# A change to a kernel

A Trainium2 kernel in raw Bass. Each change is traced through the code before it is run; then its result is given, and at the end why.

## The inputs

From the reference program:

~~~python
kernel_name = 'mk_xattn_ffn_d2_seqx_r4_5df01b'
~~~

The reference program's inputs, by name, type and shape:

~~~text
x: float32 [2, 1024, 256]
ctx_1024: float32 [2, 154, 256]
mask_SxS2_fk1: float32 [1024, 154]
L0_xattn_Wq: float32 [256, 256]
L0_xattn_bq: float32 [256]
L0_xattn_Wk: float32 [256, 256]
L0_xattn_bk: float32 [256]
L0_xattn_Wv: float32 [256, 256]
L0_xattn_bv: float32 [256]
L0_ffn_w_router: float32 [16, 256]
L0_ffn_gate_up_proj: float32 [16, 256, 1024]
L0_ffn_down_proj: float32 [16, 512, 256]
L0_ffn_w_gate: float32 [512, 256]
L0_ffn_w_up: float32 [512, 256]
L0_ffn_w_down: float32 [256, 512]
L1_xattn_fm_w: float32 [16, 16]
L1_xattn_fm_b: float32 [16]
L1_xattn_fc_w: float32 [256, 512]
L1_xattn_fc_b: float32 [256]
L1_ffn_centroids: float32 [64, 256]
L1_ffn_expert_biases: float32 [64]
L1_ffn_Ws_up: float32 [256, 128]
L1_ffn_Ws_down: float32 [128, 256]
L1_ffn_W_up: float32 [64, 256, 128]
L1_ffn_W_down: float32 [64, 128, 256]
~~~

## The kernel

This version passes the check below. Parts that the changes do not touch are left out, as marked.

~~~python
import math
from contextlib import ExitStack
import concourse.bass as bass
from concourse import mybir
F32 = mybir.dt.float32
F16 = mybir.dt.float16
I32 = mybir.dt.int32
U32 = mybir.dt.uint32
ALU = mybir.AluOpType
ACT = mybir.ActivationFunctionType
X_AXIS = mybir.AxisListType.X
P = 128
BANK = 512
LN_EPS = 1e-5
MASKED = -1000000000.0
def build(nc, x, ctxT, mask, WqT, bq, Wk, bk, Wv, bv, w_routerT, gate_up, down, w_gateT, w_upT, w_downT,
          fm_wT, fm_b, fc_wT, fc_b, centroidsT, expert_biases, Ws_up, Ws_down, W_up, W_down, out):
    TOK, D = x.shape
    NB, _, S2 = ctxT.shape
    NT = TOK // P
    TPB = NT // NB
    KC = D // P
    SL = S2 - P
    QS = float(D) ** -0.5
    E0, _, F2 = gate_up.shape
    F0 = F2 // 2
    FC0 = F0 // P
    E1, _, F1 = W_up.shape
    TOP1 = 8
    HD = fm_b.shape[0]
    NH = D // HD
# ... lines 32 to 38 stand in the diff
    RING = 8
    GROUPS0, GROUPS1 = NX0 // RING, NX1 // RING
    scaled0 = nc.dram_tensor("scaled0", [TOK, D], F32).ap()
    routed0 = nc.dram_tensor("routed0", [NX0 * P, D], F32).ap()
    XW = D + 2 * E1
    PAY = 4
    SUMS = 8
    QROWS = P + TOK
# ... lines 47 to 52 left out
    with ctx:
        def sb(name, shape, dt=F32):
            return ctx.enter_context(nc.sbuf_tensor(name, shape, dt))
        sems = {}
        STEPS = {}
        for shared, names in (
            ("attention0_psum", ("xn1T_ps", "s0_ps", "p0T_ps", "attn0_ps")),
            ("ffn0_psum", ("lg0_ps", "gate0_ps", "rank0_ps", "up0_ps", "ffn0_ps")),
            ("attention0_sbuf", ("xn1T", "p0", "p0T")),
            ("ffn0_sbuf", ("sg0", "th0")),
            ("softmax0_steps", ("s0", "nm0", "rinv0")),
            ("norm2_steps", ("x1", "stats2", "mv2", "var2", "xn2")),
# ... lines 65 to 71 stand in the diff
            ("router1_steps", ("hs1", "biased", "best1", "rep1", "sel1", "sig_d1", "place1", "sig1")),
            ("weights1_steps", ("w_exp1", "w_sig", "w_sel", "w_sum", "w_sume", "w_inv")),
            ("keys1_steps", ("key1", "sel_sum1", "slots1", "slot1")),
            ("places1_psum", ("count1_ps", "end1_ps", "expert1_ps", "row1_ps")),
            ("places1_steps", ("count1", "ntiles1", "tiles1", "start1", "began1", "active1", "origin1", "first1", "shift1",
                               "row1", "row_of1", "expert_of1")),
            ("gates1_steps", ("idx_y", "w_col")),
            ("route_psum", ("count_ps", "base_ps", "end_ps", "row_ps")),
# ... lines 80 to 88 left out
        for i, (name, loads) in enumerate((("ctx_in", NB + 6), ("mask_in", 1), ("ffn0_in", 4), ("small1_in", 6))):
# ... lines 90 to 92 left out
        for name, before in (("x1T_ps", "x0T_ps"), ("x1T", "x0T"), ("up1_ps", "eg0_ps"), ("h1", "sg0x"), ("h1T_ps", "eu0_ps"), ("h1T", "e0T"),
                             ("dn1_ps", "dn0"), ("y1_1", "y0")):
            LATER[name] = (before, NX0)
        def S(name):
            name = STEPS[name][0] if name in STEPS else name
            name = LATER[name][0] if name in LATER else name
            if name not in sems:
                sems[name] = ctx.enter_context(nc.semaphore(name))
            return sems[name]
        def nth(name, n):
            if name in LATER:
                return n + LATER[name][1]
            if name not in STEPS:
                return n
            _, step, steps = STEPS[name]
            return n * steps + (step - steps)
        def some(n):
            return not (isinstance(n, int) and n <= 0)
        X = sb("X", [P, NT, D])
        ident = sb("ident", [P, P])
# ... lines 113 to 153 left out
        region0 = sb("region0", [E1, 1])
        place0 = sb("place0", [P, NT])
        row_of = sb("row_of", [1, NX1], I32)
        w_col = sb("w_col", [P, AHEAD])
        idx_y = sb("idx_y", [P, AHEAD], I32)
        dump_at = sb("dump_at", [P, RING])
        pads = sb("pads", [P, XW])
        idx8 = sb("idx8", [P, 2, RING], I32)
# ... lines 162 to 168 stand in the diff
        best_i = sb("best_i", [P, 8], U32)
        rsum = sb("rsum", [P, 1])
        rinv = sb("rinv", [P, 1])
        nm0 = sb("nm0", [P, 1])
        sg_e = sb("sg_e", [P, E1])
        sg_d = sb("sg_d", [P, E1])
        wsum = sb("wsum", [P, 2])
        nmax2 = sb("nmax2", [P, 2, HG])
        R = sb("R", [P, E1 * KC * P + E1 * D])
        Q = sb("Q", [P, 11264])
        def carver(region, at=0):
            where = [at]
# ... lines 181 to 201 left out
        cT = r(NB, KC, S2)
        cL = r(NB, KC, SL * HG)
        wk, wq, wv = r(KC, D), r(KC, D), r(KC, D)
        bkc, bqc, bvb = r(KC), r(KC), r(D)
        kT = r(NB, KC, S2)
        qk = r(NB, KC, S2)
        bqk = r(NB, S2)
        v0 = r(NB, 2, D)
        msk = r(TPB, S2)
        xn1, xn1T, s0, p0, p0T = r(D), r(KC, P), r(S2), r(2, P), r(2, P)
# ... lines 212 to 215 left out
        key0 = r(NT, E0)
        head_at = r(HG, SL)
        one_lo0 = r(4 * P // 2).bitcast(F16).rearrange("p (k n) -> p k n", k=4)
        one_hi0 = r(4 * NX0 // 2).bitcast(F16).rearrange("p (k n) -> p k n", k=4)
        NUP = E1 * KC * F1
        w_up1 = R[:, 0:NUP].rearrange("p (e c f) -> p e c f", e=E1, c=KC)
        w_dn1 = R[:, NUP:NUP + E1 * D].rearrange("p (e d) -> p e d", e=E1)
        LATE = 24
# ... lines 224 to 234 stand in the diff
        xn4T = q(KC, P)
        pay = q(PAY, XW)
        q = carver(Q)
        g1, y1 = q(RING, XW), q(RING, D)
        x1T, h1, h1T = q(2, KC, P), q(4, F1), q(4, P)
        active1, began1, row_at = q(NX1), q(NX1), q(NX1)
        sums1 = R[:, 0:SUMS * TOP1 * D].rearrange("p (n k d) -> p n k d", n=SUMS, k=TOP1)
        PS = ctx.enter_context(nc.psum_tensor("PS", [P, 8, BANK], F32))
        def bank(b):
            return PS[:, b, :]
# ... lines 245 to 264 left out
        def _(sp):
            for b in range(NB):
                sp.dma_start(cT[:, b], chunks(ctxT[b])).then_inc(S("ctx_in"), 16)
            for dst, src in ((wk, Wk), (wq, WqT), (wv, Wv)):
                sp.dma_start(dst, chunks(src)).then_inc(S("ctx_in"), 16)
# ... lines 270 to 273 left out
            for dst, src in ((wr, w_routerT), (wg, w_gateT), (wu, w_upT), (wd, w_downT)):
                sp.dma_start(dst, chunks(src)).then_inc(S("ffn0_in"), 16)
            for dst, src in ((fcw, fc_wT), (wsu, Ws_up), (cen, centroidsT)):
                sp.dma_start(dst, chunks(src)).then_inc(S("small1_in"), 16)
# ... lines 278 to 281 left out
            for h in range(P // HD):
                dst = fm2[HD * h:HD * h + HD, h // HG, FD * (h % HG):FD * (h % HG) + HD]
# ... lines 284 to 287 left out
            for t in range(NT):
                sp.wait_ge(S("xs0"), nth("xs0", t + 1))
                sp.dma_start(scaled0[t * P:(t + 1) * P, :], xs0).then_inc(S("xs0_stored"), 16)
                at = slice(t * E1 // NT, (t + 1) * E1 // NT)
                sp.dma_start(queue1_pads[:, at], pads[:, :].unsqueeze(1).broadcast_to([P, E1 // NT, XW])).then_inc(S("pads_in"), 16)
# ... lines 293 to 330 left out
            for j in range(NX1):
                if j % RING == 0:
                    _, at = nc.values_load_multi_w_load_instructions(row_of[0:1, j:j + RING], engines=(sp.engine,), min_val=0, max_val=E1 * QROWS - P,
                                                                     skip_runtime_bounds_check_because="the row names whole tiles of the regions alone")
# ... lines 335 to 338 left out
                sp.dma_start(g1[:, k, :], queue1[bass.ds(at[k], P), :]).then_inc(S(f"x1_in{k}"), 16)
# ... lines 340 to 369 left out
        def route_vector(dve, key, one_lo, one_hi, E, NX, per, L):
# ... lines 371 to 374 left out
            dve.tensor_scalar(small[0:E, 0:NT], step128[0:E, :], tiles_of[0:E, 0:1], 0.0, ALU.is_lt, ALU.add,
                              accum_out=tiles_of[0:E, 1:2]).then_inc(S("ntiles"), 1)
            dve.wait_ge(S("ntiles"), nth("ntiles", L + 1))
            dve.tensor_copy(tiles16[0:E, 0:1], tiles_of[0:E, 1:2]).then_inc(S("tiles"), 1)
            dve.tensor_scalar(tiles16[0:E, 1:1 + P], ones16[0:E, :], tiles_of[0:E, 1:2], None, ALU.mult).then_inc(S("tiles"), 1)
            dve.wait_ge(S("base_ps"), nth("base_ps", L + 1))
            dve.tensor_scalar(base[:, 0:E], bank(1)[:, 0:E], float(P), 1.0, ALU.mult, ALU.add).then_inc(S("base"), 1)
# ... lines 382 to 386 left out
            dve.tensor_tensor(key, rank[:, :, 0:E], base[:, 0:E].unsqueeze(1).broadcast_to([P, NT, E]), ALU.add).then_inc(S("key_all"), 1)
            dve.wait_ge(S("key_all"), nth("key_all", L + 1))
            dve.tensor_tensor(key, key, sel[:, :, 0:E], ALU.mult).then_inc(S("key"), 1)
# ... lines 390 to 404 left out
            dve.tensor_scalar(slot_lo[:, 0:n], slot_hi[:, 0:n], -float(P), -1.0, ALU.mult, ALU.add).then_inc(S("lo_"), 1)
# ... lines 406 to 408 left out
            def pair4(i, t=None):
                for k in range(4):
# ... lines 411 to 416 left out
                    dve.tensor_scalar(one_hi[:, k, 0:NX], iota16[:, 0:NX], slot_hi[:, bass.ts(m, 1)], tok, ALU.is_equal, ALU.mult).then_inc(S("one_hi"), 1)
# ... lines 418 to 432 left out
        def _(pe):
            pe.wait_ge(S("ctx_in"), 16 * (NB + 6))
            for b in range(NB):
                for m in range(KC):
                    for c in range(KC):
                        i = pe.matmul(bank(2 * b + m)[:, 0:S2], wk[:, c, m * P:(m + 1) * P], cT[:, b, c, :], start=(c == 0), stop=(c == KC - 1))
                    i.then_inc(S("kT_ps"), 1)
            for b in range(NB):
                pe.wait_ge(S("kT"), KC * (b + 1))
                for m in range(KC):
                    for c in range(KC):
                        i = pe.matmul(bank(4 + 2 * b + m)[:, 0:S2], wq[:, c, m * P:(m + 1) * P], kT[:, b, c, :], start=(c == 0), stop=(c == KC - 1))
                    i.then_inc(S("qk_ps"), 1)
            for b in range(NB):
                for c in range(KC):
                    i = pe.matmul(bank(b)[0:1, 0:S2], bqc[:, c:c + 1], kT[:, b, c, :], start=(c == 0), stop=(c == KC - 1))
                i.then_inc(S("bqk_ps"), 1)
            for b in range(NB):
# ... lines 451 to 453 left out
            pe.wait_ge(S("qk"), NB * KC)
            for b in range(NB):
                for c in range(KC):
                    i = pe.matmul(bank(4 + b)[0:SL, 0:D], cT[:, b, c, P:S2], wv[:, c, :], start=(c == 0), stop=(c == KC - 1))
                i.then_inc(S("v_ps"), 1)
            def xn1_T(u):
# ... lines 460 to 462 left out
                for c in range(KC):
                    i = pe.transpose(bank(0)[:, c * P:(c + 1) * P], xn1[:, c * P:(c + 1) * P], ident[:, :])
                i.then_inc(S("xn1T_ps"), 1)
            def scores0(u, b):
# ... lines 467 to 469 left out
                for c in range(KC):
                    pe.matmul(bank(1)[:, 0:S2], xn1T[:, c, :], qk[:, b, c, :], start=(c == 0), stop=False)
                pe.matmul(bank(1)[:, 0:S2], ones_row[:, :], bqk[0:1, b, :], start=False, stop=True).then_inc(S("s0_ps"), 1)
            def probs0_T(u):
# ... lines 474 to 476 left out
                for c in range(2):
                    i = pe.transpose(bank(2)[:, c * P:(c + 1) * P], p0[:, c, :], ident[:, :])
# ... lines 479 to 486 left out
            def xn2_T(u):
# ... lines 488 to 490 left out
                for c in range(KC):
                    i = pe.transpose(bank(4)[:, c * P:(c + 1) * P], xn2[:, c * P:(c + 1) * P], ident[:, :])
# ... lines 493 to 513 left out
            def down0(t, half):
                if half == 0:
                    pe.wait_ge(S("h0"), nth("h0", t + 1))
                    pe.wait_ge(S("rank0"), nth("rank0", t + 1))
                for f in range(half * FC0 // 2, (half + 1) * FC0 // 2):
                    i = pe.matmul(bank(7)[:, 0:D], h0[:, f, :], wd[:, f, :], start=(f == 0), stop=(f == FC0 - 1))
                if half == 1:
                    i.then_inc(S("ffn0_ps"), 1)
            pe.wait_ge(S("v0"), 2 * NB)
            pe.wait_ge(S("bqk"), NB)
# ... lines 524 to 551 left out
            ffn_and_next(TPB - 2, 0, NB - 1)
            with pe.Fori(TPB - 1, NT - 2, 1) as t:
                ffn_and_next(t, NB - 1, NB - 1)
            ffn_and_next(NT - 2, NB - 1, 0, 1)
# ... lines 556 to 560 left out
            pe.wait_ge(S("cL"), NB * KC)
            pe.wait_ge(S("fmc"), 1)
            def context_features(b):
                if some(b):
                    pe.wait_ge(S("kbd"), NG * HG * b)
                for g in range(NG):
                    i = pe.matmul(bank(5 + g // 2)[:, (g % 2) * S2:(g % 2 + 1) * S2], fm2[:, g % 2, :], cT[:, b, g // 2, :], start=True, stop=True)
                i.then_inc(S("kf_ps"), 1)
                if some(b):
                    pe.wait_ge(S("vb"), b)
# ... lines 571 to 574 left out
                if some(b):
                    pe.wait_ge(S("vl"), b)
                pe.wait_ge(S("base"), 1)
                for g in range(NG):
                    pe.matmul(bank(1)[0:SL * HG, g * P:(g + 1) * P], cL[:, b, g // 2, :], fm2[:, g % 2, :], start=True, stop=False)
                    i = pe.matmul(bank(1)[0:SL * HG, g * P:(g + 1) * P], ones_row[:, 0:SL * HG], fmr[0:1, :], start=False, stop=True)
# ... lines 581 to 584 left out
            def x0_T(n, k):
# ... lines 586 to 590 left out
                for c in range(KC):
                    i = pe.transpose(bank(4 + p)[:, c * P:(c + 1) * P], g0[:, k, c * P:(c + 1) * P], ident[:, :])
                i.then_inc(S("x0T_ps"), 1)
            def gate_up0(n, k):
# ... lines 595 to 600 left out
                for half in range(2):
                    for f in range(FC0):
                        for c in range(KC):
                            at = half * F0 + f * P
                            i = pe.matmul(bank(2 * half + p)[:, f * P:(f + 1) * P], expert_w[k % WB][0][:, c, at:at + P], x0T[:, p, c, :], start=(c == 0), stop=(c == KC - 1))
                    i.then_inc(S("eg0_ps" if half == 0 else "eu0_ps"), 1)
# ... lines 607 to 628 left out
            pe.wait_ge(S("kbd"), NB * NG * HG)
            pe.wait_ge(S("vb"), NB)
            pe.wait_ge(S("vl"), NB)
# ... lines 632 to 636 left out
            def xn3_T(u):
                pe.wait_ge(S("xn3"), nth("xn3", u + 1))
                if u >= 2:
                    pe.wait_ge(S("leftT"), NG * (u - 1))
                elif u == 1:
                    pe.wait_ge(S("qf"), 1)
                for c in range(KC):
                    i = pe.transpose(bank(5)[:, c * P:(c + 1) * P], xn3[:, c * P:(c + 1) * P], ident[:, :])
                i.then_inc(S("xn3T_ps"), 1)
            def features(u):
                pe.wait_ge(S("xn3T"), u + 1)
                if u >= 1:
                    pe.wait_ge(S("leftT"), NG * (u - 1) + 1)
# ... lines 650 to 652 left out
            def scores1(t, g):
# ... lines 654 to 656 left out
                if some(NG * t + g - 1):
                    pe.wait_ge(S("prob"), NG * t + g - 1)
                for h in (0, 2, 1, 3):
                    own = slice(P // 2 * (h // 2), P // 2 * (h // 2) + P // 2)
                    i = pe.matmul(bank(s + h // 2)[:, (h % 2) * S2:(h % 2 + 1) * S2], qf[own, t % 2, g, :], kbd[own, b, HG * g + h, :], start=True, stop=True)
                i.then_inc(S("s1_ps"), 1)
            def probs1_T(t, g):
                p = g % 2
                n = NG * t + g
                pe.wait_ge(S("prob"), n + 1)
                if n:
                    pe.wait_ge(S("probT"), n)
                for h in range(HG):
                    i = pe.transpose(bank(4)[:, h * P:(h + 1) * P], prob[:, p].rearrange("p (k h) -> p h k", h=HG)[:, h, 0:P], ident[:, :])
                i.then_inc(S("probT_ps"), 1)
                if n:
                    pe.wait_ge(S("leftT"), n)
                if g == 0 and t + 1 < NT:
                    pe.wait_ge(S("xn3T"), t + 2)
                if g == 1 and t + 1 < NT:
                    pe.wait_ge(S("qf"), t + 2)
                pe.transpose(bank(5)[0:SL * HG, 0:P], prob[:, p, P * HG:S2 * HG], ident[:, :]).then_inc(S("leftT_ps"), 1)
            def attend1(t, g):
                p = g % 2
                b = t // TPB
# ... lines 682 to 704 stand in the diff
            def xn4_T(t):
                pe.wait_ge(S("xn4"), nth("xn4", t + 1))
                for c in range(KC):
                    i = pe.transpose(bank(7)[:, c * P:(c + 1) * P], xn4(t)[:, c * P:(c + 1) * P], ident[:, :])
                i.then_inc(S("xn4T_ps"), 1)
            def logits1(t):
                pe.wait_ge(S("xn4T"), t + 1)
                for c in range(KC):
# ... lines 713 to 715 left out
                i.then_inc(S("lg1_ps"), 1)
            def shared1(t):
                pe.wait_ge(S("sel1"), nth("sel1", t + 1))
                pe.wait_ge(S("aff"), t + 1)
                pe.matmul(bank(7)[:, 0:D], hs1T, wsd, start=True, stop=True).then_inc(S("ffn1_ps"), 1)
            def ranks1(t):
                if some(t):
                    pe.wait_ge(S("sel_sum1"), nth("sel_sum1", t))
                pe.matmul(bank(7)[:, D:D + E1], tri[:, :], row(sel, t), start=True, stop=False)
                pe.matmul(bank(7)[:, D:D + E1], ones16[:, :], sel_sum[:, :], start=False, stop=False)
# ... lines 726 to 731 stand in the diff
                    ranks1(t - 2)
# ... lines 733 to 740 stand in the diff
                    project(t - 1)
                attend1(t, 1)
                probs1_T(t, 2)
                if t + 1 < NT:
                    scores1(t + 1, 0)
                attend1(t, 2)
                if t >= 1:
                    xn4_T(t - 1)
                probs1_T(t, 3)
# ... lines 750 to 754 left out
                if t + 2 < NT:
                    xn3_T(t + 2)
            xn3_T(0)
            features(0)
            xn3_T(1)
            scores1(0, 0)
            scores1(0, 1)
            pe.wait_ge(S("consts1"), 1)
# ... lines 763 to 771 stand in the diff
            shared1(t)
            ranks1(t)
            pe.wait_ge(S("sel_total"), 2)
            pe.matmul(bank(0)[0:E1, 0:1], sel_sum[:, 0:E1], ones16[:, 0:1], start=True, stop=True).then_inc(S("count1_ps"), 1)
            pe.wait_ge(S("tiles1"), nth("tiles1", 1))
            pe.matmul(bank(1)[0:E1, 0:1], triinc[0:E1, 0:E1], tiles16[0:E1, 0:1], start=True, stop=True).then_inc(S("end1_ps"), 1)
            pe.wait_ge(S("active1"), nth("active1", 1))
            pe.matmul(bank(2)[:, 0:NX1], expert_rep[:, :], active1[0:E1, :], start=True, stop=True).then_inc(S("expert1_ps"), 1)
            pe.wait_ge(S("shift1"), nth("shift1", 1))
            pe.matmul(bank(0)[0:1, 0:NX1], tiles_of[0:E1, 3:4], active1[0:E1, :], start=True, stop=True).then_inc(S("row1_ps"), 1)
            def x1_T(j):
                k = j % RING
                pe.wait_ge(S(f"x1_in{k}"), nth(f"x1_in{k}", 16 * (j // RING + 1)))
                for c in range(KC):
                    i = pe.transpose(bank(j % 2)[:, c * P:(c + 1) * P], g1[:, k, c * P:(c + 1) * P], ident[:, :])
                i.then_inc(S("x1T_ps"), 1)
            def experts(at):
                _, e = nc.values_load_multi_w_load_instructions(expert_of[0:1, at:at + 4], engines=(pe.engine,), min_val=0, max_val=E1 - 1,
# ... lines 790 to 799 left out
            def h1_T(j):
# ... lines 801 to 803 left out
                pe.transpose(bank(4 + j % 2)[:, 0:P], h1[:, j % 4, :], ident[:, :]).then_inc(S("h1T_ps"), 1)
# ... lines 805 to 826 left out
        def _(act):
# ... lines 828 to 830 left out
            for b in range(NB):
                for m in range(KC):
                    act.wait_ge(S("qk_ps"), KC * b + m + 1)
                    act.activation(qk[:, b, m, :], bank(4 + 2 * b + m)[:, 0:S2], ACT.Copy, scale=QS).then_inc(S("qk"), 1)
            for b in range(NB):
                act.wait_ge(S("bqk_ps"), b + 1)
                act.activation(bqk[0:1, b, :], bank(b)[0:1, 0:S2], ACT.Copy, scale=QS).then_inc(S("bqk"), 1)
            def xn1_T(u):
# ... lines 839 to 841 left out
                act.activation(xn1T.rearrange("p c n -> p (c n)"), bank(0)[:, 0:D], ACT.Copy).then_inc(S("xn1T"), 1)
            def probs0(u):
# ... lines 844 to 848 left out
                act.activation(p0.rearrange("p c n -> p (c n)")[:, 0:S2], s0, ACT.Exp, bias=nm0[:, :], accum_out=rsum[:, :]).then_inc(S("p0"), 1)
            def probs0_T(u):
# ... lines 851 to 853 left out
                act.activation(p0T.rearrange("p c n -> p (c n)"), bank(2)[:, 0:2 * P], ACT.Copy).then_inc(S("p0T"), 1)
            def xn2_T(u):
# ... lines 856 to 858 left out
                act.activation(xn2T.rearrange("p c n -> p (c n)"), bank(4)[:, 0:D], ACT.Copy).then_inc(S("xn2T"), 1)
            def score0(t):
# ... lines 861 to 863 left out
                act.activation(sg_e[:, 0:1], best[:, 0:1], ACT.Exp, scale=-1.0).then_inc(S("sg0"), 1)
# ... lines 865 to 886 left out
            with act.Fori(1, NT - 2, 1) as t:
                ffn_and_next(t)
            ffn_and_next(NT - 2, 1)
            ffn_and_next(NT - 1, 0)
            act.wait_ge(S("fmc_ps"), 1)
            act.activation(fmc, bank(5)[:, 0:1], ACT.Copy).then_inc(S("fmc"), 1)
            act.wait_ge(S("fmc"), 1)
# ... lines 894 to 900 stand in the diff
                    for h in range(HG):
                        rows = slice(FD * h, FD * h + FD)
                        act.activation(kbd[rows, b, HG * g + h, :], bank(5 + g // 2)[rows, (g % 2) * S2:(g % 2 + 1) * S2], ACT.Exp,
                                       bias=fmk[rows, :]).then_inc(S("kbd"), 1)
                act.wait_ge(S("vf_ps"), b + 1)
                act.activation(vb[:, b, :, 0:FD], bank(7).rearrange("p (h f) -> p h f", h=NH), ACT.Exp).then_inc(S("vb"), 1)
                act.wait_ge(S("vl_ps"), b + 1)
                act.activation(vl[0:SL * HG, b, :, 0:FD], bank(1)[0:SL * HG, :].rearrange("p (h f) -> p h f", h=NH), ACT.Exp).then_inc(S("vl"), 1)
            def x0_T(n, k):
# ... lines 910 to 913 left out
                act.activation(x0T[:, k % 2].rearrange("p c n -> p (c n)"), bank(4 + k % 2)[:, 0:D], ACT.Copy).then_inc(S("x0T"), 1)
# ... lines 915 to 929 left out
            def xn3_T(u):
# ... lines 931 to 933 left out
                act.activation(xn3T.rearrange("p c n -> p (c n)"), bank(5)[:, 0:D], ACT.Copy).then_inc(S("xn3T"), 1)
            def features(u):
                act.wait_ge(S("qf_ps"), nth("qf_ps", u + 1))
                if u >= 2:
                    act.wait_ge(S("s1_ps"), NG * (u - 1))
                act.activation(qf[:, u % 2].rearrange("p g n -> p (g n)"), bank(5), ACT.Exp, bias=fmc).then_inc(S("qf"), 1)
            def probs1(t, g):
                act.wait_ge(S("nmax"), NG * t + g + 1)
                if some(NG * t + g - 1):
# ... lines 943 to 949 stand in the diff
                if some(NG * t + g - 1):
                    act.wait_ge(S("o_ps"), NG * t + g - 1)
                act.activation(leftT[0:SL * HG, g % 2], bank(5)[0:SL * HG, 0:P], ACT.Copy).then_inc(S("leftT"), 1)
# ... lines 953 to 963 stand in the diff
                    act.wait_ge(S("hs1"), nth("hs1", t))
                act.activation(th1, bank(7)[:, E1:E1 + P], ACT.Tanh, scale=0.5).then_inc(S("th1"), 1)
                act.activation(row(weight, t), bank(7)[:, 0:E1], ACT.Exp, scale=-1.0).then_inc(S("aff"), 1)
            def attention1(t):
# ... lines 968 to 978 stand in the diff
                if t + 1 < NT:
                    probs1(t + 1, 0)
                if t >= 1:
                    xn4_T(t - 1)
                probs1_T(t, 3)
                if t >= 1:
                    logits1(t - 1)
                if t + 1 < NT:
                    probs1(t + 1, 1)
            xn3_T(0)
            features(0)
            probs1(0, 0)
# ... lines 991 to 997 stand in the diff
                act.wait_ge(S("x1T_ps"), nth("x1T_ps", j + 1))
                act.activation(x1T[:, j % 2].rearrange("p c n -> p (c n)"), bank(j % 2)[:, 0:D], ACT.Copy).then_inc(S("x1T"), 1)
            def silu1(j):
                act.wait_ge(S("up1_ps"), nth("up1_ps", j + 1))
                if j >= 4:
                    act.wait_ge(S("h1T_ps"), nth("h1T_ps", j - 3))
                act.activation(h1[:, j % 4, :], bank(2 + j % 2)[:, 0:F1], ACT.Silu).then_inc(S("h1"), 1)
            def out_x1(j):
# ... lines 1006 to 1010 left out
                act.activation(y1[:, k], bank(6 + j % 2)[:, 0:D], ACT.Copy, scale=w_col[:, j % AHEAD:j % AHEAD + 1]).then_inc(S("y1_0"), 1)
# ... lines 1012 to 1024 left out
        def _(dve):
# ... lines 1026 to 1042 left out
            dve.wait_ge(S("ctx_in"), 16 * (NB + 6))
            for b in range(NB):
                for m in range(KC):
                    dve.wait_ge(S("kT_ps"), KC * b + m + 1)
                    dve.tensor_scalar(kT[:, b, m, :], bank(2 * b + m)[:, 0:S2], bkc[:, m:m + 1], None, ALU.add).then_inc(S("kT"), 1)
            for b in range(NB):
                dve.wait_ge(S("v_ps"), b + 1)
                dve.tensor_tensor(v0[:, b, 0, :], bank(2 + b)[:, 0:D], bvb, ALU.add).then_inc(S("v0"), 1)
            for b in range(NB):
                dve.wait_ge(S("v_ps"), NB + b + 1)
                dve.tensor_tensor(v0[0:SL, b, 1, :], bank(4 + b)[0:SL, 0:D], bvb[0:SL, :], ALU.add).then_inc(S("v0"), 1)
            dve.wait_ge(S("rstd1"), 1)
            dve.wait_ge(S("mask_in"), 16)
            def norm1(u):
                if some(u):
                    dve.wait_ge(S("xn1T_ps"), nth("xn1T_ps", u))
                dve.tensor_scalar(xn1, row(X, u), row(mv_all, u)[:, 0:1], rstd_all[:, bass.ts(u, 1)], ALU.subtract, ALU.mult).then_inc(S("xn1"), 1)
            def softmax0(u, m):
# ... lines 1061 to 1063 left out
                dve.scalar_tensor_tensor(s0, row(msk, m), MASKED, bank(1)[:, 0:S2], ALU.mult, ALU.add).then_inc(S("s0"), 1)
                dve.wait_ge(S("s0"), nth("s0", u + 1))
                dve.tensor_reduce(nm0[:, :], s0, X_AXIS, ALU.max, negate=True).then_inc(S("nm0"), 1)
            def residual1(u):
                dve.wait_ge(S("p0"), nth("p0", u + 1))
                dve.reciprocal(rinv[:, :], rsum[:, :]).then_inc(S("rinv0"), 1)
                dve.wait_ge(S("attn0_ps"), nth("attn0_ps", u + 1))
                dve.wait_ge(S("rinv0"), nth("rinv0", u + 1))
                dve.scalar_tensor_tensor(row(X, u), bank(3)[:, 0:D], rinv[:, :], row(X, u), ALU.mult, ALU.add).then_inc(S("x1"), 1)
# ... lines 1073 to 1082 left out
            def norm_apply(t, name, dst):
                dve.wait_ge(S("rstd" + name), t + 1)
                dve.tensor_scalar(dst, row(X, t), mv[:, 0:1], rstd[:, :], ALU.subtract, ALU.mult).then_inc(S("xn" + name), 1)
# ... lines 1086 to 1089 left out
            def router0(t):
# ... lines 1091 to 1109 left out
                dve.reciprocal(sg_d[:, 1:2], sg_d[:, 0:1]).then_inc(S("score0"), 1)
# ... lines 1111 to 1113 left out
                dve.tensor_scalar(xs0, xn2, sg_d[:, 1:2], None, ALU.mult).then_inc(S("xs0"), 1)
# ... lines 1115 to 1118 left out
            def gated0(t):
                dve.wait_ge(S("th0"), nth("th0", t + 1))
                dve.scalar_tensor_tensor(a0, th0, 1.0, bank(5), ALU.add, ALU.mult).then_inc(S("ha0"), 1)
            def hidden0(t):
# ... lines 1123 to 1126 left out
                dve.scalar_tensor_tensor(h0.rearrange("p c n -> p (c n)"), a0, 0.5, bank(6), ALU.mult, ALU.mult).then_inc(S("h0"), 1)
# ... lines 1128 to 1163 left out
            for a in range(2):
                i = dve.tensor_scalar(fmv[:, a, :, 1, :], fmv[:, a, :, 0, :], -1.0, None, ALU.mult)
            fmrv = fmr[0:1, :].rearrange("p (h s e) -> p h s e", s=2, e=HD)
            dve.tensor_scalar(fmrv[:, :, 1, :], fmrv[:, :, 1, :], -1.0, None, ALU.mult).then_inc(S("fm_row"), 1)
            for b in range(NB):
                for c in range(KC):
                    dst = cL[:, b, c, :].rearrange("p (k h) -> p k h", h=HG)
                    dve.tensor_copy(dst, cT[:, b, c, P:S2].unsqueeze(2).broadcast_to([P, SL, HG])).then_inc(S("cL"), 1)
            route_vector(dve, key0, one_lo0, one_hi0, E0, NX0, 1, 0)
            dve.wait_ge(S("kbd"), NB * NG * HG)
            dve.wait_ge(S("vb"), NB)
            for b in range(NB):
                dve.wait_ge(S("vl"), b + 1)
                for h in range(HG):
                    dve.wait_ge(S("head_of"), 1)
                    own = vl[0:SL * HG, b, :, :].rearrange("p (g h) v -> p g h v", h=HG)[:, :, h, :]
                    dve.tensor_scalar(own, own, head_of[0:SL * HG, h:h + 1], None, ALU.mult).then_inc(S("vl_own"), 1)
            dve.wait_ge(S("vl_own"), NB * HG)
            dve.sem_inc(S("setup1_done"), 1)
            def hidden_x0(n, k):
# ... lines 1184 to 1189 left out
                dve.tensor_tensor(e0T[:, p].rearrange("p c n -> p (c n)"), sg0[:, p], bank(2 + p), ALU.mult).then_inc(S("e0T"), 1)
# ... lines 1191 to 1217 left out
            def softmax1(t, g):
                dve.wait_ge(S("s1_ps"), NG * t + g + 1)
                if some(NG * t + g - 1):
                    dve.wait_ge(S("prob"), NG * t + g - 1)
                src = PS[:, 2 * (g % 2):2 * (g % 2) + 2, 0:2 * S2].rearrange("p b (h k) -> p b h k", h=2)
                dve.tensor_reduce(nmax2[:, g % 2, :].rearrange("p (b h) -> p b h", b=2), src, X_AXIS, ALU.max, negate=True).then_inc(S("nmax"), 1)
            def probs1_T(t, g):
                dve.wait_ge(S("probT_ps"), NG * t + g + 1)
# ... lines 1226 to 1243 stand in the diff
                dve.tensor_tensor(row(X, t), row(X, t), bank(7)[:, 0:D], ALU.add).then_inc(S("x3"), 1)
                dve.wait_ge(S("x3"), nth("x3", t + 1))
                dve.sem_inc(S("waited_dve"), 1)
                dve.bn_stats(stats4[:, :], row(X, t)).then_inc(S("stats4"), 1)
                dve.wait_ge(S("stats4"), nth("stats4", t + 1))
                dve.sem_inc(S("waited_dve"), 1)
                dve.bn_aggr(mv4[:, :], stats4[:, :]).then_inc(S("mv4"), 1)
                dve.wait_ge(S("mv4"), nth("mv4", t + 1))
                dve.tensor_scalar(var4[:, :], mv4[:, 1:2], LN_EPS, None, ALU.add).then_inc(S("var4"), 1)
            def norm4(t):
# ... lines 1254 to 1256 left out
                dve.tensor_scalar(xn4(t), row(X, t), mv4[:, 0:1], rstd4[:, :], ALU.subtract, ALU.mult).then_inc(S("xn4"), 1)
            def router1(t):
                dve.wait_ge(S("lg1_ps"), nth("lg1_ps", t + 1))
                dve.wait_ge(S("th1"), t + 1)
                dve.wait_ge(S("aff"), t + 1)
                if some(t):
                    dve.wait_ge(S("ffn1_ps"), nth("ffn1_ps", t))
                dve.scalar_tensor_tensor(hs1T, th1, 1.0, bank(7)[:, E1:E1 + P], ALU.add, ALU.mult).then_inc(S("hs1"), 1)
# ... lines 1265 to 1277 left out
                dve.wait_ge(S("sel1"), nth("sel1", t + 1))
                dve.tensor_tensor_scan(pay[:, s, D + E1:XW].bitcast(I32), row(sel, t), row(sel, t), place0[:, t:t + 1], ALU.add, ALU.max).then_inc(S("place1"), 1)
                dve.wait_ge(S("sig_d1"), nth("sig_d1", t + 1))
                dve.reciprocal(pay[:, s, D:D + E1], pay[:, s, D:D + E1]).then_inc(S("sig1"), 1)
            def back_end1(t):
                dve.wait_ge(S("rank1_ps"), nth("rank1_ps", t + 1))
                dve.scalar_tensor_tensor(row(X, t), bank(7)[:, 0:D], 0.5, row(X, t), ALU.mult, ALU.add).then_inc(S("x3s"), 1)
# ... lines 1285 to 1315 stand in the diff
                    norm3(t + 2)
                if t >= 1:
                    router1(t - 1)
            dve.wait_ge(S("small1_in"), 16 * 6)
            dve.memset(sel_sum[:, :], 0.0).then_inc(S("sums_zeroed"), 1)
            dve.wait_ge(S("sums_zeroed"), 1)
            residual2(0)
            norm3(0)
            residual2(1)
            norm3(1)
            softmax1(0, 0)
# ... lines 1327 to 1339 stand in the diff
            dve.sem_inc(S("sel_total"), 1)
            def step(name):
                dve.wait_ge(S(name), nth(name, 1))
            count, ntiles, start, shift, origin, first = (tiles_of[0:E1, i:i + 1] for i in range(6))
            step("count1_ps")
            dve.tensor_copy(count, bank(0)[0:E1, 0:1]).then_inc(S("count1"), 1)
            step("count1")
            dve.tensor_scalar(small[0:E1, 0:NT], step128[0:E1, :], count, 0.0, ALU.is_lt, ALU.add, accum_out=ntiles).then_inc(S("ntiles1"), 1)
# ... lines 1348 to 1354 left out
            dve.scalar_tensor_tensor(active1[0:E1, :], iota16[0:E1, :], bank(1)[0:E1, 0:1], began1[0:E1, :], ALU.is_lt, ALU.mult).then_inc(S("active1"), 1)
            dve.tensor_tensor(origin, region0[:, :], count, ALU.add).then_inc(S("origin1"), 1)
            step("origin1")
            dve.scalar_tensor_tensor(first, bank(1)[0:E1, 0:1], -float(P), origin, ALU.mult, ALU.add).then_inc(S("first1"), 1)
# ... lines 1359 to 1368 left out
            dve.reciprocal(weight[:, :, :], weight[:, :, :]).then_inc(S("w_sig"), 1)
            dve.wait_ge(S("w_sig"), nth("w_sig", 1))
            dve.tensor_tensor(weight[:, :, :], weight[:, :, :], sel[:, :, :], ALU.mult).then_inc(S("w_sel"), 1)
# ... lines 1372 to 1376 left out
            dve.reciprocal(rstd_all[:, :], rstd_all[:, :]).then_inc(S("w_inv"), 1)
# ... lines 1378 to 1390 left out
            def out_x1(j):
# ... lines 1392 to 1396 left out
                dve.tensor_scalar(y1[:, k], bank(6 + j % 2)[:, 0:D], w_col[:, j % AHEAD:j % AHEAD + 1], None, ALU.mult).then_inc(S("y1_1"), 1)
# ... lines 1398 to 1407 left out
            for t in range(NT):
# ... lines 1409 to 1413 left out
                dve.scalar_tensor_tensor(X[:, t, :], part[:, 0], rstd_all[:, t:t + 1], X[:, t, :], ALU.mult, ALU.add).then_inc(S("final"), 1)
        @block.gpsimd
        def _(pool):
            pool.memset(ident[:, :], 0.0).then_inc(S("pool_const"), 1)
# ... lines 1418 to 1421 left out
            pool.affine_select(out=head_at, in_=head_at, compare_op=ALU.not_equal, fill=1.0, base=0, pattern=[[-1, HG], [-HG, SL]], channel_multiplier=1).then_inc(S("pool_const"), 1)
            pool.affine_select(out=ident[:, :], in_=ident[:, :], compare_op=ALU.not_equal, fill=1.0, base=0, pattern=[[-1, P]], channel_multiplier=1).then_inc(S("pool_const"), 1)
# ... lines 1424 to 1434 left out
            pool.iota(place0[:, :], pattern=[[P * TOP1, NT]], base=DUMPS - 1, channel_multiplier=TOP1, allow_small_or_imprecise_dtypes=True).then_inc(S("pool_const1"), 1)
            pool.iota(expert_rep[:, :], pattern=[[0, P]], base=0, channel_multiplier=1, allow_small_or_imprecise_dtypes=True).then_inc(S("pool_const1"), 1)
            pool.iota(region0[:, :], pattern=[[0, 1]], base=0, channel_multiplier=QROWS, allow_small_or_imprecise_dtypes=True).then_inc(S("pool_const1"), 1)
            pool.wait_ge(S("keys_const"), 2)
            pool.memset(key_l[0:1, :], float(QROWS)).then_inc(S("pool_const1"), 1)
            pool.iota(key_r[0:1, :], pattern=[[1, E1]], base=0, channel_multiplier=0, allow_small_or_imprecise_dtypes=True).then_inc(S("pool_const1"), 1)
            pool.wait_ge(S("pool_const1"), 7)
# ... lines 1442 to 1449 stand in the diff
            def power(name, t):
                pool.wait_ge(S("var" + name), nth("var" + name, t + 1))
                pool.tensor_tensor(out=rstd[:, :], in0=var_eps[:, :], in1=neg_half[:, 0:1], op=ALU.pow).then_inc(S("rstd" + name), 1)
            def power4(t):
                pool.wait_ge(S("var4"), nth("var4", t + 1))
                pool.tensor_tensor(out=rstd4[:, :], in0=var4[:, :], in1=neg_half[:, 0:1], op=ALU.pow).then_inc(S("rstd4"), 1)
            pool.memset(kbd, 0.0).then_inc(S("setup1_zeroed"), 1)
# ... lines 1457 to 1459 left out
            def gathers(i, L, src, dst, before):
                for s in range(2):
# ... lines 1462 to 1467 left out
                    for k in range(RING):
# ... lines 1469 to 1471 left out
                        pool.indirect_dma_start(out=dst[:, k, :], out_offset=None, in_=src,
# ... lines 1473 to 1484 left out
            def queue_rows(t, at, count):
                pool.wait_ge(S("slot1"), nth("slot1", t + 1))
                pool.wait_ge(S("sig1"), nth("sig1", t + 1))
                for k in range(at, at + count):
# ... lines 1489 to 1546 left out
~~~

## The check

Each version is built for the chip and then run in the instruction-level simulator with its race detector on. The run must end, and the outputs must be finite and agree with the reference within bounds. A version can fail by a data race, a semaphore race, a deadlock, NaN or inf, wrong values, a read of memory that it has not written, or a refusal by the build. The simulator fills memory that was never written with NaN and refuses most reads of bytes that still belong to an earlier tile.

## Change 1, to the kernel above

~~~diff
--- before.py
+++ after.py
@@ -32,7 +32,6 @@
     FD = 2 * HD
     HG = P // FD
     NG = NH // HG
-    VW = FD + 1
     NX0 = 32
     NX1 = 192
     assert NX0 >= E0 - 1 + TOK // P and NX1 >= E1 - 1 + TOK * TOP1 // P
@@ -65,7 +64,7 @@
             ("router0_steps", ("lg0", "best0", "best_i0", "top0", "sel0", "sgd0", "score0", "xs0")),
             ("hidden0_steps", ("ha0", "h0")),
             ("counts0_steps", ("rank0", "sel_sum0")),
-            ("projection1_psum", ("ofT_ps", "fc_ps", "xn4T_ps", "lg1_ps", "ffn1_ps", "rank1_ps")),
+            ("projection1_psum", ("fc_ps", "xn4T_ps", "lg1_ps", "ffn1_ps", "rank1_ps")),
             ("query1_psum", ("xn3T_ps", "qf_ps")),
             ("norm3_steps", ("x2", "stats3", "mv3", "var3", "xn3", "x2b")),
             ("norm4_steps", ("x3", "stats4", "mv4", "var4", "xn4")),
@@ -162,7 +161,8 @@
         head_of = sb("head_of", [P, HG])
         log_scale = sb("log_scale", [P, 1])
         one_col = sb("one_col", [P, 1])
-        den = sb("den", [P, 2 * HG])
+        den = sb("den", [P, 2, NH])
+        inv = sb("inv", [P, NH])
         lg = sb("lg", [P, E1])
         lg2 = sb("lg2", [P, E1])
         best = sb("best", [P, 8])
@@ -224,11 +224,11 @@
         r = carver(R, NUP + (E1 - LATE) * D)
         prob = r(2, S2 * HG)
         probT, leftT = r(2, HG, P), r(2, P)
-        of, ofT = r(NH, FD), r(NG, P)
+        ofT, invT = r(NG, P), r(NG, P)
         th1, hs1T = r(P), r(P)
         yg, xn3, xn3T, qf = r(D), r(D), r(KC, P), r(2, NG, P)
         q = carver(Q)
-        kbd, vb, vl = q(NB, NH, S2), q(NB, NH, VW), q(NB, NH, VW)
+        kbd, vb, vl = q(NB, NH, S2), q(NB, NH, FD), q(NB, NH, FD)
         fcw, wsu, wsd, cen = q(NG, D), q(KC, F1), q(D), q(KC, E1)
         fcb, ebb = q(D), q(E1)
         fm2, fmr, fmc, fmk = q(2, P), q(P), q(1), q(1)
@@ -682,23 +682,26 @@
                 pe.wait_ge(S("leftT"), NG * t + g + 1)
                 pe.wait_ge(S("probT"), NG * t + g + 1)
                 if g % 2 == 0:
-                    if some((NG // 2) * t + g // 2):
-                        pe.wait_ge(S("of"), (NG // 2) * t + g // 2)
-                o = bank(6)[:, p * HG * VW:(p + 1) * HG * VW]
-                pe.matmul(o, leftT[0:SL * HG, p, :], vl[0:SL * HG, b, HG * g:HG * (g + 1), :].rearrange("p h v -> p (h v)"), start=True, stop=True)
+                    if some((NG // 2) * (t - 1) + g // 2 + 1):
+                        pe.wait_ge(S("of"), (NG // 2) * (t - 1) + g // 2 + 1)
+                o = bank(6)[:, g * P:(g + 1) * P]
+                pe.matmul(o, vl[0:SL * HG, b, HG * g:HG * (g + 1), :].rearrange("p h v -> p (h v)"), leftT[0:SL * HG, p, :], start=True, stop=True)
                 for h in range(HG):
-                    i = pe.matmul(o[:, h * VW:(h + 1) * VW], probT[:, p, h, :], vb[:, b, HG * g + h, :], start=False, stop=True, skip_group_check=True)
+                    i = pe.matmul(o[FD * h:FD * (h + 1), :], vb[:, b, HG * g + h, :], probT[:, p, h, :], start=False, stop=True, skip_group_check=True)
                 i.then_inc(S("o_ps"), 1)
-            def of_T(t):
+            def inv_T(t):
+                pe.wait_ge(S("inv"), t + 1)
+                if t:
+                    pe.wait_ge(S("invT"), t)
+                for g in range(NG):
+                    for h in range(HG):
+                        i = pe.matmul(bank(g)[FD * h:FD * (h + 1), 2 * S2:2 * S2 + P], inv[:, HG * g + h:HG * g + h + 1].broadcast_to([P, FD]), ident[:, :], start=True, stop=True)
+                i.then_inc(S("invT_ps"), 1)
+            def project(t):
                 pe.wait_ge(S("of"), (NG // 2) * (t + 1))
                 if t:
                     pe.wait_ge(S("x3s"), t)
                     pe.wait_ge(S("key1"), nth("key1", t))
-                for g in range(NG):
-                    i = pe.transpose(bank(7)[:, g * P:(g + 1) * P], of[:, HG * g:HG * (g + 1), :].rearrange("p h f -> p (h f)"), ident[:, :])
-                i.then_inc(S("ofT_ps"), 1)
-            def project(t):
-                pe.wait_ge(S("ofT"), t + 1)
                 for g in range(NG):
                     i = pe.matmul(bank(7)[:, 0:D], ofT[:, g, :], fcw[:, g, :], start=(g == 0), stop=(g == NG - 1))
                 i.then_inc(S("fc_ps"), 1)
@@ -726,6 +729,8 @@
                 pe.matmul(bank(7)[:, D:D + E1], key_l[:, :], key_r[:, :], start=False, stop=True).then_inc(S("rank1_ps"), 1)
             def attention1(t):
                 probs1_T(t, 0)
+                if t >= 1:
+                    inv_T(t - 1)
                 scores1(t, 2)
                 if t >= 2:
                     shared1(t - 2)
@@ -733,8 +738,6 @@
                 if t + 1 < NT:
                     features(t + 1)
                 attend1(t, 0)
-                if t >= 1:
-                    of_T(t - 1)
                 probs1_T(t, 1)
                 scores1(t, 3)
                 if t >= 1:
@@ -763,9 +766,9 @@
             for t in range(NT):
                 attention1(t)
             t = NT - 1
+            inv_T(t)
             shared1(t - 1)
             ranks1(t - 1)
-            of_T(t)
             project(t)
             xn4_T(t)
             logits1(t)
@@ -894,7 +897,7 @@
             act.wait_ge(S("log_scale"), 2)
             act.activation(fmk, fmc, ACT.Identity, bias=log_scale[:, :]).then_inc(S("fmk"), 1)
             act.wait_ge(S("fmk"), 1)
-            act.wait_ge(S("setup1_zeroed"), 3)
+            act.wait_ge(S("setup1_zeroed"), 1)
             for b in range(NB):
                 act.wait_ge(S("kf_ps"), b + 1)
                 for g in range(NG):
@@ -943,7 +946,7 @@
                     act.wait_ge(S("leftT_ps"), NG * t + g - 1)
                 for h in range(HG):
                     src = bank(2 * (g % 2) + h // 2)[:, (h % 2) * S2:(h % 2 + 1) * S2]
-                    i = act.activation(prob[:, g % 2].rearrange("p (k h) -> p h k", h=HG)[:, h, :], src, ACT.Exp, bias=nmax2[:, g % 2, h:h + 1])
+                    i = act.activation(prob[:, g % 2].rearrange("p (k h) -> p h k", h=HG)[:, h, :], src, ACT.Exp, bias=nmax2[:, g % 2, h:h + 1], accum_out=den[:, t % 2, HG * g + h:HG * g + h + 1])
                 i.then_inc(S("prob"), 1)
             def probs1_T(t, g):
                 act.wait_ge(S("leftT_ps"), NG * t + g + 1)
@@ -953,11 +956,11 @@
             def xn4_T(t):
                 act.wait_ge(S("xn4T_ps"), nth("xn4T_ps", t + 1))
                 act.activation(xn4T.rearrange("p c n -> p (c n)"), bank(7)[:, 0:D], ACT.Copy).then_inc(S("xn4T"), 1)
-            def of_T(t):
-                act.wait_ge(S("ofT_ps"), nth("ofT_ps", t + 1))
-                if some(t):
-                    act.wait_ge(S("fc_ps"), nth("fc_ps", t))
-                act.activation(ofT.rearrange("p g n -> p (g n)"), bank(7), ACT.Copy).then_inc(S("ofT"), 1)
+            def inv_T(t):
+                act.wait_ge(S("invT_ps"), t + 1)
+                if t:
+                    act.wait_ge(S("of"), (NG // 2) * t)
+                act.activation(invT, PS[:, 0:NG, 2 * S2:2 * S2 + P], ACT.Copy).then_inc(S("invT"), 1)
             def logits1(t):
                 act.wait_ge(S("lg1_ps"), nth("lg1_ps", t + 1))
                 if some(t):
@@ -968,11 +971,11 @@
                 if t + 1 < NT:
                     xn3_T(t + 1)
                 probs1_T(t, 0)
+                if t >= 1:
+                    inv_T(t - 1)
                 probs1(t, 2)
                 if t + 1 < NT:
                     features(t + 1)
-                if t >= 1:
-                    of_T(t - 1)
                 probs1_T(t, 1)
                 probs1(t, 3)
                 probs1_T(t, 2)
@@ -991,7 +994,7 @@
             probs1(0, 1)
             for t in range(NT):
                 attention1(t)
-            of_T(NT - 1)
+            inv_T(NT - 1)
             xn4_T(NT - 1)
             logits1(NT - 1)
             def x1_T(j):
@@ -1226,18 +1229,19 @@
                 if some(NG * t + g - 1):
                     dve.wait_ge(S("o_ps"), NG * t + g - 1)
                 dve.tensor_copy(probT[:, g % 2].rearrange("p h n -> p (h n)"), bank(4)).then_inc(S("probT"), 1)
-            def heads(t, g):
-                half = g // 2
-                dve.wait_ge(S("o_ps"), NG * t + g + 1)
-                if some((NG // 2) * t + half):
-                    dve.wait_ge(S("of"), (NG // 2) * t + half)
-                o = bank(6)[:, 0:2 * HG * VW].rearrange("p (h v) -> p h v", v=VW)
-                dve.reciprocal(den[:, :], o[:, :, FD]).then_inc(S("den"), 1)
-                dve.wait_ge(S("den"), (NG // 2) * t + half + 1)
-                if half == 0:
-                    if some(t):
-                        dve.wait_ge(S("ofT_ps"), nth("ofT_ps", t))
-                dve.tensor_tensor(of[:, 2 * HG * half:2 * HG * (half + 1), :], o[:, :, 0:FD], den[:, :].unsqueeze(2).broadcast_to([P, 2 * HG, FD]), ALU.mult).then_inc(S("of"), 1)
+            def inverse(t):
+                dve.wait_ge(S("prob"), NG * (t + 1))
+                if t:
+                    dve.wait_ge(S("invT_ps"), t)
+                dve.reciprocal(inv[:, :], den[:, t % 2, :]).then_inc(S("inv"), 1)
+            def heads(t):
+                dve.wait_ge(S("o_ps"), NG * (t + 1))
+                dve.wait_ge(S("invT"), t + 1)
+                if t:
+                    dve.wait_ge(S("fc_ps"), nth("fc_ps", t))
+                for half in range(2):
+                    at = slice(2 * P * half, 2 * P * (half + 1))
+                    dve.tensor_tensor(ofT.rearrange("p g n -> p (g n)")[:, at], bank(6)[:, at], invT.rearrange("p g n -> p (g n)")[:, at], ALU.mult).then_inc(S("of"), 1)
             def residual3(t):
                 dve.wait_ge(S("fc_ps"), nth("fc_ps", t + 1))
                 dve.wait_ge(S("x2b"), nth("x2b", t + 1))
@@ -1285,31 +1289,34 @@
                 if some(t):
                     dve.wait_ge(S("slots1"), nth("slots1", t))
                 dve.tensor_tensor(keys1[:, :], bank(7)[:, D:D + E1], row(sel, t), ALU.mult).then_inc(S("key1"), 1)
+            def slots_of(t):
                 dve.tensor_tensor(sel_sum[:, :], sel_sum[:, :], row(sel, t), ALU.add).then_inc(S("sel_sum1"), 1)
                 dve.wait_ge(S("key1"), nth("key1", t + 1))
                 dve.max(slots8[:, :], keys1[:, :]).then_inc(S("slots1"), 1)
                 dve.wait_ge(S("slots1"), nth("slots1", t + 1))
                 dve.tensor_scalar(slot1[:, t * TOP1:(t + 1) * TOP1], slots8[:, :], -1.0, None, ALU.add).then_inc(S("slot1"), 1)
             def attention1(t):
+                probs1_T(t, 0)
                 if t >= 1:
-                    heads(t - 1, 3)
-                probs1_T(t, 0)
+                    heads(t - 1)
                 softmax1(t, 2)
                 if t >= 2:
                     back_end1(t - 2)
+                probs1_T(t, 1)
+                softmax1(t, 3)
+                if t >= 2:
+                    slots_of(t - 2)
                 if t + 2 < NT:
                     residual2(t + 2)
-                probs1_T(t, 1)
-                softmax1(t, 3)
                 if t >= 1:
                     residual3(t - 1)
-                heads(t, 1)
                 probs1_T(t, 2)
                 if t + 1 < NT:
                     softmax1(t + 1, 0)
                 if t >= 1:
                     norm4(t - 1)
                 probs1_T(t, 3)
+                inverse(t)
                 if t + 1 < NT:
                     softmax1(t + 1, 1)
                 if t + 2 < NT:
@@ -1327,13 +1334,15 @@
             softmax1(0, 1)
             for t in range(NT):
                 attention1(t)
-            heads(NT - 1, 3)
             t = NT - 1
+            heads(t)
             back_end1(t - 1)
+            slots_of(t - 1)
             residual3(t)
             norm4(t)
             router1(t)
             back_end1(t)
+            slots_of(t)
             dve.wait_ge(S("sel_sum1"), nth("sel_sum1", NT))
             dve.wait_ge(S("x3s"), NT)
             dve.sem_inc(S("attention1_done"), 1)
@@ -1442,8 +1451,6 @@
             pool.sem_inc(S("consts1"), 1)
             pool.memset(one_col[:, :], 1.0).then_inc(S("log_scale"), 1)
             pool.memset(log_scale[:, :], math.log(QS)).then_inc(S("log_scale"), 1)
-            pool.memset(vl[:, :, :, FD:VW], 1.0).then_inc(S("setup1_zeroed"), 1)
-            pool.memset(vb[:, :, :, FD:VW], 1.0).then_inc(S("setup1_zeroed"), 1)
             pool.wait_ge(S("neg_half"), 1)
             pool.wait_ge(S("var1"), 1)
             pool.tensor_tensor(out=rstd_all[:, :], in0=rstd_all[:, :], in1=neg_half[:, :], op=ALU.pow).then_inc(S("rstd1"), 1)
~~~

### Trace

1. Hunks in order.
- `VW` removed; `ofT_ps` dropped from `projection1_psum`.
- `den` becomes [P, 2, NH]; new `inv` [P, NH]; `of` replaced by `invT` r(NG, P); `vb`, `vl` width FD.
- PE `attend1`: new `of` wait, output `bank(6)[:, g*P:(g+1)*P]`, operands swapped.
- PE `of_T` replaced by `inv_T`, writing `bank(g)[FD*h:FD*(h+1), 2*S2:2*S2+P]` for banks 0..NG-1; `project` takes over `of_T`'s waits.
- PE schedule: `inv_T(t-1)` between `probs1_T(t,0)` and `scores1(t,2)`; tail `inv_T(t)`.
- ACT: `setup1_zeroed` wait 3 to 1; `accum_out=den[...]` on `probs1`; `inv_T` copies `PS[:, 0:NG, ...]` to `invT`; schedule and tail.
- DVE: `inverse`, new `heads(t)`, `slots_of` split off, schedule and tail.
- Pool: two memsets of the ones column removed.

2. Constants. Passing `features` reads all of `bank(5)` as NG*P columns, so NG = 4. `for h in (0, 2, 1, 3)` gives HG = 4, FD = 32, NH = 16. The new window needs 2*S2+P ≤ 512, so S2 ≤ 192. `leftT[0:SL*HG]` needs SL*4 ≤ 128, so S2 ≤ 160, and the window ends at 448 or less. It fits. Scores hold columns 0:2*S2 of banks 0..3: `softmax1` reads banks 2*(g%2) and 2*(g%2)+1, so even groups use banks 0,1 and odd groups banks 2,3.

3. `projection1_psum`. Six steps become five. The `fc_ps`, `xn4T_ps`, `lg1_ps`, `ffn1_ps` and `rank1_ps` increments remain, and the printed waits go through `nth`. The diff shows no remaining use of `ofT_ps`. The numbering stays consistent.

4. `setup1_zeroed`. Two of the three increments go. `pool.memset(kbd, 0.0)` remains and gives 1, matching the new wait. Lines 1457 to 1459 are left out. `vb`/`vl` columns 0:FD are all written by the Exp activations, so no unwritten column remains.

5. Deadlock at t=1? DVE `inverse(0)` follows `probs1_T(0,3)` and waits prob ≥ 4, which ACT `probs1(0,3)` gives. PE `inv_T(0)` waits inv ≥ 1. ACT `inv_T(0)` waits invT_ps ≥ 1. DVE `heads(0)` waits o_ps ≥ 4 and invT ≥ 1. PE `attend1(1,0)` waits of ≥ 2*0+0+1 = 1, and `heads(0)` precedes `softmax1(1,2)` without needing later PE work. No cycle appears. `attend1(0,0)` gives -1 and `attend1(0,2)` gives 0, both skipped by `some`.

6. PE `inv_T(t-1)` writes all four score banks, every quadrant (h = 0..3). Who else is in banks 0..3 at that time? Take t=1.
- PE order: `probs1_T(0,3)`, (left-out lines 750 to 754, which must hold `scores1(1,1)` since `softmax1(t+1,1)` waits on it), `xn3_T(2)`, `probs1_T(1,0)`, `inv_T(0)`.
- Among the waits PE has passed: prob ≥ 5 in `probs1_T(1,0)`, inv ≥ 1 in `inv_T(0)`.
- prob ≥ 5 covers ACT `probs1(1,0)`, the reader of banks 0,1, and through its nmax wait `softmax1(1,0)`. Banks 0,1 are clear.
- Banks 2,3 hold group (1,1). DVE order is `probs1_T(0,3)`, `inverse(0)`, `softmax1(1,1)`. The inv increment comes from the instruction just before the `tensor_reduce` over `PS[:, 2:4, 0:2*S2]`.
- ACT `probs1(1,1)` reads `bank(2)` and `bank(3)` and raises prob to 6. PE does not wait for prob ≥ 6 until `probs1_T(1,1)`, after `inv_T(0)`. `probs1_T(1,0)` also waits probT ≥ 4, leftT ≥ 4 and xn3T ≥ 3; ACT `xn3_T(2)` is issued after `probs1(1,1)` in ACT's order (`probs1(t+1,1)` closes `attention1(0)`, `xn3_T(2)` opens `attention1(1)`).

7. That last wait has to be weighed, since it may close step 6. `if g == 0 and t + 1 < NT: pe.wait_ge(S("xn3T"), t + 2)` at t=1 waits xn3T ≥ 3. ACT increments: `xn3_T(0)` in the prologue gives 1, `xn3_T(1)` in `attention1(0)` gives 2, `xn3_T(2)` in `attention1(1)` gives 3. So PE starts `inv_T(0)` after an ACT instruction issued behind `probs1(1,1)`. The Trainium skill, page "PSUM — Partial Sum Buffer", states that the ScalarE queue is strict FIFO. `probs1(1,1)` waited nmax ≥ 6, so `softmax1(1,1)` had completed. FIFO issue makes this ordering likely for t+1 < NT; lines 931 to 933 are left out. Step 6 is therefore not a certain fault on middle trips.

8. Last trip, t = NT-1. The guard `t + 1 < NT` is false, so the xn3T wait is skipped. PE `probs1_T(NT-1,0)` waits only prob ≥ 4t+1, probT ≥ 4t and leftT ≥ 4t. Those last two come from DVE and ACT `probs1_T(t-1,3)`, both issued before `softmax1(t,1)` and `probs1(t,1)`. Then `inv_T(NT-2)` waits inv ≥ NT-1, from `inverse(NT-2)`, also before `softmax1(t,1)`, and invT ≥ NT-2, which is older still. Nothing places the PE writes into banks 2,3 after the DVE reduce or the ACT Exp reading those banks. The same skill page states that two engines on one bank and quadrant collide even at disjoint columns. This conflict is unordered.

9. ACT `inv_T(t-1)` reads `PS[:, 0:4, 2*S2:...]`, banks 0..3, after invT_ps ≥ t. PE's next instruction is `scores1(t,2)`, writing banks 0,1. Its printed wait is prob ≥ 4t+1, already met. Lines 654 to 656 are left out, but they predate the `invT` semaphore and the diff adds no `invT` wait there. The only `invT` wait on PE is in the next `inv_T`. So at t=1, both the ACT copy and the `scores1(1,2)` matmuls are released by the end of `inv_T(0)`: a PE write and an ACT read on banks 0 and 1, all quadrants, with nothing between them. DVE `softmax1(t,2)` is safe, because `heads(t-1)` waits invT first. This conflict recurs on every trip from t=1.

10. Bank 6. `heads(t-1)` half 0 raises of to 2(t-1)+1, which releases `attend1(t,0)` to write columns 0:128 while half 1 still reads `bank(6)[:, 256:512]`. On PE, `scores1(t,2)`, `shared1`, `ranks1` and `features` stand between. `features` waits on ACT semaphores, and `attend1` waits probT ≥ 4t+1, issued before `heads`. For t=1 nothing printed covers half 1. This is a third same-bank overlap at disjoint columns.

11. `den` and `inv`. `den[:, t%2]` is rewritten by `probs1(t+2,0)`, which waits nmax from `softmax1(t+2,0)`, issued on DVE well after `inverse(t)`. The prob increment sits on the last of four activations. `inv` is rewritten only after invT_ps ≥ t. `invT` is rewritten after of ≥ 2t. `ofT` is rewritten after `fc_ps`, and `project` waits of ≥ 2(t+1). These are ordered.

12. Operands and values. The outputs start at partitions 0/32/64/96 with 32 columns, which are legal column tiles. The per-head matmuls add onto columns that the `start=True` matmul wrote on all quadrants. The stationary `broadcast_to([P, FD])` has step 0; the Trainium skill does not say whether the build takes it. The arithmetic vl^T·leftT + vb^T·probT, scaled by 1/den per token column, matches the old result.

13. Weighing. No deadlock and no value error follow from the printed lines. A refusal of the broadcast operand is possible but unshown. The unordered bank sharing in step 9 is met first, at t=1, on every trip; steps 10 and 8 follow. The forecast is a data race in the form of a PSUM bank conflict, with a pass only if the detector compares bytes rather than banks.

Verdict before the run: it fails with a data race (chance of passing: 27 in 100).

### Result

The version failed with a data race.

~~~text
PsumBankConflict: PSUM bank conflict (core 0): Activation READ(PS) and the earlier PE WRITE(PS) both use PSUM bank 0, partitions 0-31, and nothing orders them: the earlier instruction is PE instruction #1455 and engine Activation is only synchronized with PE instructions through #1452.
Prior Instruction I-4034 :  PE Matmult out=[dt.float32@PS_set+154:[[4096, 128], [1, 154]]] in=[dt.float32@Q_set+1386:[[11264, 64], [1, 154]], dt.float32@R_set+31952:[[32768, 64], [1, 128]]] start_tensor_calc=True stop_tensor_calc=True tile_size=(64, 128) tile_position=(0, 0) 
Current Instruction I-12890 : ACT Activation wait:S[invT_ps]>=1 out=[dt.float32@R_set+29648:[[32768, 128], [1, 512]]] in=[dt.float32@PS_set+308:[[4096, 128], [512, 4], [1, 128]], 0, 1, 0] func=ActivationFunctionType.Copy  update:S[invT]++1
~~~

## Trying a fix

Step 9 found it. PE #1455, writing at `PS_set+154`, is the `h = 1` matmul of `scores1(1, 2)`; Activation's `invT_ps>=1` covers PE only through #1452. `scores1` must follow `invT`. Steps 8 and 10 name the same slip on `prob` and `of`; both waits are mended too.

~~~diff
--- before.py
+++ after.py
@@ -683,6 +683,6 @@
                 pe.wait_ge(S("probT"), NG * t + g + 1)
                 if g % 2 == 0:
-                    if some((NG // 2) * (t - 1) + g // 2 + 1):
-                        pe.wait_ge(S("of"), (NG // 2) * (t - 1) + g // 2 + 1)
+                    if some((NG // 2) * t):
+                        pe.wait_ge(S("of"), (NG // 2) * t)
                 o = bank(6)[:, g * P:(g + 1) * P]
                 pe.matmul(o, vl[0:SL * HG, b, HG * g:HG * (g + 1), :].rearrange("p h v -> p (h v)"), leftT[0:SL * HG, p, :], start=True, stop=True)
@@ -692,10 +692,10 @@
             def inv_T(t):
                 pe.wait_ge(S("inv"), t + 1)
-                if t:
-                    pe.wait_ge(S("invT"), t)
+                pe.wait_ge(S("prob"), min(NG * (t + 1) + 2, NG * NT))
                 for g in range(NG):
                     for h in range(HG):
                         i = pe.matmul(bank(g)[FD * h:FD * (h + 1), 2 * S2:2 * S2 + P], inv[:, HG * g + h:HG * g + h + 1].broadcast_to([P, FD]), ident[:, :], start=True, stop=True)
                 i.then_inc(S("invT_ps"), 1)
+                pe.wait_ge(S("invT"), t + 1)
             def project(t):
                 pe.wait_ge(S("of"), (NG // 2) * (t + 1))
~~~

The PE now writes banks 0 to 3 in `inv_T` only after `probs1(t + 1, 0)` and `probs1(t + 1, 1)` have read them, leaves `inv_T` only after the ACT copy, and enters bank 6 only after both halves of `heads`. The awaited ACT and DVE work needs only earlier PE work in the printed order, so a deadlock is unlikely. The `min` keeps the tail count at `NG * NT`. The remaining risk is a left-out line or a later fault that the first one hid. Chance of passing: 83 in 100.

The patched version passed the check.

The pass confirms that the three waits together give an order the check accepts and that the printed counts build no deadlock; the version was not run on a chip. No run tested the `prob` or `of` wait alone. The patch cures the fault and keeps the change, but gives up PE's overlap with the `invT` copy and the overlap of `attend1(t, 0)` with `heads` half 1. The forecast's "in the printed order" is false: `scores1(t + 1, 1)` stands in left-out lines, likely 750 to 754.

## Why change 1 failed

The message shows the check's rule at work: an ACT read and a PE write in one PSUM bank and partition range need an order, although their columns (308 to 435 read, 154 to 307 written) do not meet. Before the change only `softmax1` and `probs1` read the score banks in this loop, so the `prob` wait in `scores1` covered every reader.

The Trainium skill, page "PSUM — Partial Sum Buffer", agrees: overlapping accesses of two engines to one bank and quadrant raise a collision error even at disjoint columns and mostly corrupt colliding reads, so a chip would be harmed where the two accesses overlap in time (not run).

The trace in hindsight. Step 9 decided it and named the pair that the run reported. Step 2's bound holds: S2 = 154, window end 436.

Steps 4, 9 and 10 rested on left-out lines; step 6 guessed where `scores1(1,1)` stands; step 7 leaned on ScalarE queue order. The doubt of steps 12 and 13 is settled: the build took the `broadcast_to([P, FD])` operand, and the detector compares banks.

The faults of steps 8 and 10 were never reported by a run of their own. The patched version closes both orders: `inv_T` waits `prob` through group 1 of the next trip, and `attend1(t, 0)` waits `of` ≥ 2t, both halves of `heads(t - 1)`.

To carry over. When a change places a new PSUM result in the spare columns of a bank already in use, list every engine's access to that bank. Check that the new write comes after the other engines' earlier accesses in the same quadrants, and that the next PE write there comes after the new reader. A direct wait or a chain of waits will do; disjoint columns give no protection.
